# Windowed attention block with MLP and gated multi-kernel convolution

A Trainium2 kernel in raw Bass, and a series of changes to it. Each change is traced through the code, then its result is given.

The kernel runs five instruction streams, ordered only by named semaphores, over column groups of 512 (`G`). A prologue treats group 0. Each attention `step(g, nxt, prev, par)` then computes scores and weighted values for group `g`, the first normalisation and the query, key and value products for `nxt`, and the projection, residual and second normalisation for `prev`. For each normalisation the scalar engine writes a high part into `parts[:, 0, :]`, Pool (the vector engine for group 0's first normalisation) writes the remainder into `parts[:, 1, :]`, and the tensor engine multiplies both by `center_average` into PSUM. The PSUM banks `NORM`, `MISC0` and `MISC1` are each written two or three times within a step. Later stages run the MLP, a pointwise layer, gates and a convolution built from high and low weight parts.

## The inputs

The reference program's inputs, by name, type and shape:

~~~text
x: float32 [8, 64, 32, 32]
L0_conv_ln1_scale: float32 [64]
L0_conv_ln1_bias: float32 [64]
L0_conv_w_qkv: float32 [64, 192]
L0_conv_b_qkv: float32 [192]
L0_conv_w_proj: float32 [64, 64]
L0_conv_b_proj: float32 [64]
L0_conv_rel_bias_table: float32 [225, 8]
L0_conv_ln2_scale: float32 [64]
L0_conv_ln2_bias: float32 [64]
L0_conv_w_mlp1: float32 [64, 256]
L0_conv_b_mlp1: float32 [256]
L0_conv_w_mlp2: float32 [256, 64]
L0_conv_b_mlp2: float32 [64]
L1_conv_pw1_w: float32 [64, 64]
L1_conv_pw1_b: float32 [64]
L1_conv_fc1_w: float32 [128, 64]
L1_conv_fc1_b: float32 [128]
L1_conv_fc2_w: float32 [64, 128]
L1_conv_fc2_b: float32 [64]
L1_conv_off_w: float32 [6, 64]
L1_conv_off_b: float32 [6]
L1_conv_dw3: float32 [64, 1, 3, 3]
L1_conv_dw5: float32 [64, 1, 5, 5]
L1_conv_dw7: float32 [64, 1, 7, 7]
L1_conv_pw_w: float32 [64, 192]
L1_conv_pw_b: float32 [64]
~~~

## The kernel

This version passes the check below. Parts that the changes do not touch are left out, as marked.

~~~python
import numpy as np
import concourse.bass as bass
from concourse import mybir
from contextlib import ExitStack
B, C, H, W = 8, 64, 32, 32
WS, NH, HD = 8, 8, 8
NB4 = B // 2
PIX = H * W
COLS = NB4 * PIX
G = 512
NG = COLS // G
NW = G // (WS * WS)
T = WS * WS
HIDDEN = 4 * C
KS = C // 2
KERNELS = (3, 5, 7)
TAP = 7
PAD = TAP // 2
PATCH = WS * (2 * WS - 1)
PW = W + 2 * PAD
PIMG = PW * (H + 2 * PAD)
SHIFTS = 128 // KS
NKT = (TAP + 1) // SHIFTS * TAP
SIMG = PW * (PIMG // PW - (SHIFTS - 1))
NTAP = NKT * 2
GATES = ((0, NB4 // 2), (NB4 // 2, NB4 // 2))
EPS1 = 1e-5
SCALE = float(HD) ** -0.5
# ... lines 29 to 41 left out
_CONST = {
# ... lines 43 to 60 left out
NCONST = _n
_WEIGHTS = {"vec": 16, "proj_w": 128, "mlp2_w": 2 * C, "pw1_w": 128, "fc1_w": 2 * C, "fc2_w": C, "off_w": 6,
            "off_bias": 6, "fc2_bias": C, "fuse_w": 3 * C, "taps": 3 * NTAP}
_RAW = {"qkv": 3 * 128, "proj": 128, "mlp1": HIDDEN}
def _columns(sizes):
    at, n = {}, 0
    for name, size in sizes.items():
        at[name] = (n, n + size)
        n += size
    return at, n
_WAT, NWEIGHT = _columns(_WEIGHTS)
_RAT, NRAW = _columns(_RAW)
NFIRST = _AT["average"][1]
def _constants():
    return np.ascontiguousarray(np.concatenate([np.asarray(v, np.float32) for v in _CONST.values()], axis=1))
def conv_seq_kernel(nc, d, out):
    F32, F32R = mybir.dt.float32, mybir.dt.float32r
    ALU, ACT, AX = mybir.AluOpType, mybir.ActivationFunctionType, mybir.AxisListType
    ctx = ExitStack()
    with ctx:
        attention_memory = ExitStack()
        def sb(name, shape, dt=F32, stack=ctx):
            return stack.enter_context(nc.sbuf_tensor(name, shape, dt))
        def sem(name):
            return ctx.enter_context(nc.semaphore(name))
        consts = sb("consts", [128, NCONST])
        center_average = sb("center_average", [128, 2, 128], F32R)
        def const(name):
            a, b = _AT[name]
            return consts[:, a:b]
# ... lines 91 to 94 left out
        def weight(name):
            a, b = _WAT[name]
            return weights[:, a:b]
# ... lines 98 to 123 left out
        def at(name, shape, dt=F32):
            return sb(name, shape, dt, attention_memory)
# ... lines 126 to 169 left out
        psum = ctx.enter_context(nc.psum_tensor("psum", [128, 8, 512], F32))
        NORM, MISC0, MISC1, MAX0, PROB0, PV = 0, 1, 2, 3, 5, 7
        S = {n: sem(n) for n in (
# ... lines 173 to 183 left out
        def x_view(g, s):
            base = g * G + s * (G // 2)
            return x[:, bass.ds(base, G // 2)].rearrange("p (a w b) -> p w a b", a=WS, b=WS)
        def stripe(t, s):
            return t[:, s * (G // 2):(s + 1) * (G // 2)].rearrange("p (w a b) -> p w a b", a=WS, b=WS)
        def image_rows(part, n, b4, half):
            img = images[:, part, bass.ds(b4, 1), :].rearrange("p b (y x) -> p (b y) x", x=PW)
            return img[:, PAD + half * 16:PAD + half * 16 + 16, PAD:PAD + W]
        def taps_window(w, m):
            o = (TAP - KERNELS[m]) // 2
            w = w.rearrange("p (h x) (r o) -> p h (x r) o", h=NKT // TAP, r=2)
            return w[:, :, 2 * o:2 * (TAP - o), :]
        def factors(b4, bh, m):
            o = (TAP - KERNELS[m]) // 2
            shape = [128, NKT // TAP, 2 * KERNELS[m], C]
            tap = tap_w[:, m, bass.ds(2 * b4 + bh, 1), :]
            tap = tap.rearrange("p b (h x) -> p (b h) x", h=NKT // TAP)[:, :, 2 * o:2 * (TAP - o)]
            return tap.unsqueeze(3).to_broadcast(shape), fuse_w[:, m, :].unsqueeze(1).unsqueeze(1).to_broadcast(shape)
        GATE_STEPS, GATE_PE, GATE_ACT = 19, 3, 4
        def low_part(engine, whole, high, low):
            return engine.tensor_tensor(low, whole, high.bitcast(F32), ALU.subtract)
        def low_of_x(engine, n):
            for s in range(2):
                ins = low_part(engine, x_view(n, s), stripe(parts[:, 0, :], s), stripe(parts[:, 1, :], s))
            ins.then_inc(S["x_low"], 1)
        def low_of_square(engine):
            low_part(engine, square, parts[:, 0, :], parts[:, 1, :]).then_inc(S["square_low"], 1)
        block = ctx.enter_context(nc.Block())
        @block.sync
        def _(sp):
            def load_x(b4, columns, done):
                for bh in range(2):
                    sp.dma_start(x[bh * C:(bh + 1) * C, b4 * PIX + columns.start:b4 * PIX + columns.stop],
                                 d["x"][bh * NB4 + b4, :, columns]).then_inc(done, 16)
# ... lines 218 to 227 left out
            def copy_images(b4, bh):
                sp.wait_ge(S["po_images"], NB4 + 2 * b4 + 2)
                for r in range(SHIFTS):
                    src = images[bh * C:bh * C + KS, :, bass.ds(b4, 1), r * PW:r * PW + SIMG].rearrange("p l b f -> p (l b) f")
                    sp.dma_start(shifted[r * KS:(r + 1) * KS, bh, :, :].bitcast(F32), src.bitcast(F32)).then_inc(S[f"shift_in{bh}"], 16)
            def store(b4, bh):
                sp.wait_ge(S["dv_result"], 2 * b4 + bh + 1)
                sp.dma_start(out[bass.ds(bh * NB4 + b4, 1), :, :].rearrange("b c f -> (b c) f"),
                             x2[bh * C:(bh + 1) * C, bass.ds(b4 * PIX, PIX)]).then_inc(S["out_done"], 16)
            copy_images(0, 0)
            copy_images(0, 1)
# ... lines 239 to 247 left out
        def _(pool):
# ... lines 249 to 252 left out
            def q_head(n, par, s):
                if not (isinstance(n, int) and n < 2):
                    pool.wait_ge(S["pe_scores"], NW * (n - 1))
                pool.wait_ge(S["ac_q"], n + 1)
                shape = [128, NW // 2, NH, T]
# ... lines 258 to 262 left out
            def low_of_x1(c):
                pool.wait_ge(S["ac_x1"], c + 1)
                low_part(pool, x1[:, bass.ds(c * G, G)], parts[:, 0, :], parts[:, 1, :]).then_inc(S["x1_low"], 1)
            def low_of_square2(c):
                pool.wait_ge(S["ac_sq2"], c + 1)
                low_part(pool, square2, parts[:, 0, :], parts[:, 1, :]).then_inc(S["square2_low"], 1)
            def step(nxt, prev, par):
                if nxt is not None:
                    pool.wait_ge(S["ac_x"], nxt + 1)
                    low_of_x(pool, nxt)
                    pool.wait_ge(S["ac_sq"], nxt + 1)
                    low_of_square(pool)
                if prev is not None:
                    low_of_x1(prev)
                if nxt is not None:
                    q_head(nxt, 1 - par, 0)
                if prev is not None:
                    low_of_square2(prev)
                if nxt is not None:
                    q_head(nxt, 1 - par, 1)
# ... lines 283 to 291 left out
            low_of_square2(NG - 1)
            pool.wait_ge(S["pe_scores"], NW * NG)
            for b4 in range(NB4):
                for part in range(2):
# ... lines 296 to 299 left out
            def low_image(n, b4, half):
                pool.wait_ge(S["ac_relu"], n + 1)
                pool.tensor_tensor(image_rows(1, n, b4, half), relu_out[:, half, :].rearrange("p (y x) -> p y x", x=W),
                                   image_rows(0, n, b4, half).bitcast(F32), ALU.subtract).then_inc(S["po_images"], 1)
            def products(b4, bh):
                u = 2 * b4 + bh
                if u >= 2:
                    pool.wait_ge(S["low_weights"], u - 1)
                pool.tensor_tensor(taps_window(whole_w[:, bh], 2), *factors(b4, bh, 2), ALU.mult).then_inc(S["po_product"], 1)
                if u > 0:
                    pool.wait_ge(S["dv_whole"], u)
                pool.tensor_tensor(product3[:], *factors(b4, bh, 0), ALU.mult).then_inc(S["po_product"], 1)
            def low_weights(b4, bh):
                pool.wait_ge(S["ac_high"], 2 * b4 + bh + 1)
                pool.tensor_tensor(conv_w[bh][:, 1], whole_w[:, bh], conv_w[bh][:, 0].bitcast(F32), ALU.subtract
                                   ).then_inc(S["low_weights"], 1)
# ... lines 316 to 335 left out
        NBLOCKS, NZERO = 3, 6
        @block.scalar
        def _(act):
            act.dma_start(consts[:, 0:NFIRST], d["consts"][:, 0:NFIRST]).then_inc(S["center_in"], 16)
            act.dma_start(vec, d["weights"][:, 0:_WAT["vec"][1]]).then_inc(S["qkv_in"], 16)
            nqkv = _RAT["qkv"][1]
            act.dma_start(raw[:, 0:nqkv], d["raw"][:, 0:nqkv]).then_inc(S["qkv_in"], 16)
            act.dma_start(raw[:, nqkv:], d["raw"][:, nqkv:]).then_inc(S["raw_in"], 16)
            act.dma_start(weights[:, _WAT["vec"][1]:], d["weights"][:, _WAT["vec"][1]:]).then_inc(S["weights_in"], 16)
            def high_of_x(n):
                for s in range(2):
                    ins = act.copy(stripe(parts[:, 0, :], s), x_view(n, s))
                ins.then_inc(S["ac_x"], 1)
            def square_of_centered(n):
                act.wait_ge(S["pe_xc"], n + 1)
                act.activation(parts[:, 0, :], psum[:, NORM, :], ACT.Square)
                act.activation(square, psum[:, NORM, :], ACT.Square).then_inc(S["ac_sq"], 1)
            def inverse_deviation(n):
                act.wait_ge(S["pe_var"], n + 1)
                act.activation(logvar, psum[:, MISC0, :], ACT.Ln, bias=eps[:, 0:1]).then_inc(S["ac_log"], 1)
                act.wait_ge(S["ac_log"], n + 1)
                act.activation(rstd[:], logvar, ACT.Exp, scale=-0.5).then_inc(S["ac_rstd"], 1)
            def evacuate_qkv(n, par):
                act.wait_ge(S["pe_q"], n + 1)
                if not (isinstance(n, int) and n == 0):
                    act.wait_ge(S["po_qh"], 2 * n)
                act.activation(q[:], psum[:, MISC0, :], ACT.Identity, bias=q_bias[:, 0:1], scale=SCALE).then_inc(S["ac_q"], 1)
                act.wait_ge(S["pe_k"], n + 1)
                act.activation(k[:], psum[:, MISC1, :], ACT.Identity, bias=qkv_bias[:, 1:2]).then_inc(S["ac_k"], 1)
                act.wait_ge(S["pe_v"], n + 1)
                vb = v_blocks[:, par, :].rearrange("p (w two h e) -> p w two h e", two=2, h=NH, e=32)
                vp = psum[:, MAX0 + 1, :].rearrange("p (w b h e) -> p w b h e", b=2, h=NH, e=HD)
                for odd in range(2):
                    for bh in range(2):
                        act.copy(vb[bh * C:(bh + 1) * C, :, odd, :, bh * HD:(bh + 1) * HD],
                                 vp[odd * T:(odd + 1) * T, :, bh, :, :]).then_inc(S["ac_v"], 1)
            def exponentials(g, w):
                act.wait_ge(S["pe_scores"], NW * g + w + 1)
                act.activation(probs[:, w, :], psum[:, PROB0 + w % 2, :], ACT.Exp).then_inc(S["ac_probs"], 1)
            def evacuate_projection(c):
                act.wait_ge(S["pe_proj"], c + 1)
                act.activation(projected[:], psum[:, MISC1, :], ACT.Identity, bias=proj_bias[:, 0:1]).then_inc(S["ac_proj"], 1)
            def high_of_x1(c):
                act.wait_ge(S["dv_x1"], c + 1)
                act.copy(parts[:, 0, :], x1[:, bass.ds(c * G, G)]).then_inc(S["ac_x1"], 1)
            def square_of_centered2(c):
                act.wait_ge(S["pe_xc2"], c + 1)
                act.activation(parts[:, 0, :], psum[:, NORM, :], ACT.Square)
                act.activation(square2, psum[:, NORM, :], ACT.Square).then_inc(S["ac_sq2"], 1)
            def inverse_deviation2(c):
                act.wait_ge(S["pe_var2"], c + 1)
                act.activation(logvar2, psum[:, MISC1, :], ACT.Ln, bias=eps[:, 0:1]).then_inc(S["ac_log2"], 1)
                act.wait_ge(S["ac_log2"], c + 1)
                act.activation(rstd2[:], logvar2, ACT.Exp, scale=-0.5).then_inc(S["ac_rstd2"], 1)
            def step(g, nxt, prev, par):
                if nxt is not None:
                    high_of_x(nxt)
                    square_of_centered(nxt)
                exponentials(g, 0)
                exponentials(g, 1)
                if nxt is not None:
                    inverse_deviation(nxt)
                exponentials(g, 2)
                if prev is not None:
                    evacuate_projection(prev)
                exponentials(g, 3)
                if prev is not None:
                    high_of_x1(prev)
                if nxt is not None:
                    evacuate_qkv(nxt, 1 - par)
                exponentials(g, 4)
                if prev is not None:
                    square_of_centered2(prev)
                exponentials(g, 5)
                exponentials(g, 6)
                if prev is not None:
                    inverse_deviation2(prev)
                exponentials(g, 7)
            act.add_instruction(mybir.InstLoadActFuncSet(name=nc.get_next_instruction_name(), engine=mybir.EngineType.Activation, act_func_set_id=6))
            act.wait_ge(S["x_first"], 32)
            high_of_x(0)
            square_of_centered(0)
            act.wait_ge(S["eps_set"], 1)
            inverse_deviation(0)
            act.wait_ge(S["qkv_ready"], 1)
            act.wait_ge(S["zeroed"], NBLOCKS)
            evacuate_qkv(0, 0)
            act.wait_ge(S["x_rest"], 32 * NB4)
            act.wait_ge(S["weights_ready"], 1)
            step(0, 1, None, 0)
            with act.Fori(0, NG // 2 - 1) as i:
                step(2 * i + 1, 2 * i + 2, 2 * i, 1)
                step(2 * i + 2, 2 * i + 3, 2 * i + 1, 0)
            step(NG - 1, None, NG - 2, 1)
            def gelu(n, par, blocks=range(4)):
                for m in blocks:
                    act.wait_ge(S["pe_mlp1"], 4 * n + m + 1)
                    act.activation(hidden[:, par, m, :], psum[:, HIDDEN0 + m, :], ACT.Gelu,
                                   bias=mlp1_bias[:, m % 2:m % 2 + 1]).then_inc(S["ac_gelu"], 1)
            def evacuate_mlp(n, par):
                act.wait_ge(S["pe_mlp2"], n + 1)
                act.activation(mlp_out[:, par, :], psum[:, MLP, :], ACT.Identity, bias=vec[:, 8:9]).then_inc(S["ac_mlp"], 1)
            def relu(n, b4, half):
                act.wait_ge(S["pe_pw1"], n + 1)
                act.wait_ge(S["po_images"], n + NB4 - 1)
                bank = psum[:, PW1[half], :]
                act.activation(relu_out[:, half, :], bank, ACT.Relu, bias=vec[:, 9:10])
                act.activation(image_rows(0, n, b4, half), bank.rearrange("p (y x) -> p y x", x=W), ACT.Relu,
                               bias=vec[:, 9:10]).then_inc(S["ac_relu"], 1)
# ... lines 445 to 449 left out
                act.wait_ge(S["gate_dve"], k * GATE_STEPS + 6)
                act.activation(mem["offset"], mem["offset"], ACT.Tanh).then_inc(S["gate_act"], 1)
                act.wait_ge(S["gate_act"], k * GATE_ACT + 2)
                act.activation(mem["gain"], mem["offset"], ACT.Sigmoid).then_inc(S["gate_act"], 1)
                act.activation(mem["shift"], mem["offset"], ACT.Tanh).then_inc(S["gate_act"], 1)
            def high_weights(u, bh):
                act.wait_ge(S["dv_whole"], u + 1)
                if not (isinstance(u, int) and u < 2):
                    act.wait_ge(S["pe_conv"], u - 1)
                act.copy(conv_w[bh][:, 0], whole_w[:, bh]).then_inc(S["ac_high"], 1)
            gelu(0, 0)
            evacuate_projection(NG - 1)
            high_of_x1(NG - 1)
            act.wait_ge(S["pe_pv"], 2 * NG)
            gelu(1, 1, range(0, 2))
            square_of_centered2(NG - 1)
            gelu(1, 1, range(2, 4))
            inverse_deviation2(NG - 1)
            evacuate_mlp(0, 0)
            with act.Fori(0, NG // 2 - 2) as i:
                gelu(2 * i + 2, 0)
                evacuate_mlp(2 * i + 1, 1)
                relu(2 * i, i, 0)
                gelu(2 * i + 3, 1)
                evacuate_mlp(2 * i + 2, 0)
# ... lines 475 to 492 left out
        def _(pe):
            def over_channels(bank, which):
                for part in range(2):
                    ins = pe.matmul(psum[:, bank, :], center_average[:, which, :], parts[:, part, :], start=part == 0, stop=part == 1)
                return ins
            def centered(n):
                pe.wait_ge(S["x_low"], n + 1)
                over_channels(NORM, 0).then_inc(S["pe_xc"], 1)
            def variance(n, first=False):
                pe.wait_ge(S["square_low"], n + 1)
                if not first:
                    pe.wait_ge(S["dv_maxt"], n)
                over_channels(MISC0, 1).then_inc(S["pe_var"], 1)
            def qkv(n, first=False, second=False):
                pe.wait_ge(S["dv_normed"], n + 1)
                pe.matmul(psum[:, MISC0, :], qkv_w[:, 0, :], normed[:], start=True, stop=True).then_inc(S["pe_q"], 1)
                if not (first or second):
                    pe.wait_ge(S["ac_proj"], n - 1)
                pe.matmul(psum[:, MISC1, :], qkv_w[:, 1, :], normed[:], start=True, stop=True).then_inc(S["pe_k"], 1)
                if not first:
                    pe.wait_ge(S["dv_max"], NW * n)
                for m in range(4):
                    ins = pe.matmul(psum[:, MAX0 + 1, m * 128:(m + 1) * 128], normed[:, m * 128:(m + 1) * 128],
                                    qkv_w[:, 2, :], start=True, stop=True)
                ins.then_inc(S["pe_v"], 1)
            def scores_for_max(n, w):
                if w == 0:
                    pe.wait_ge(S["dv_qb"], n + 1)
                    pe.wait_ge(S["dv_kh"], n + 1)
                if w == 1:
                    pe.wait_ge(S["ac_v"], 4 * (n + 1))
                if w >= 2:
                    pe.wait_ge(S["dv_max"], NW * n + w - 1)
                pe.matmul(psum[:, MAX0 + w % 2, :], q_blocks[:, w, :], k_heads[:, w, :, :], start=True, stop=False)
                pe.matmul(psum[:, MAX0 + w % 2, :], reverse[:], rel[:, 0, :], start=False, stop=True).then_inc(S["pe_max"], 1)
            def transpose_maxima(n):
                pe.wait_ge(S["dv_max"], NW * (n + 1))
                pe.wait_ge(S["ac_q"], n + 1)
                pe.matmul(psum[0:C, MISC0, 0:128], maxima[:], const("ident"), start=True, stop=True).then_inc(S["pe_maxt"], 1)
            def scores(g, w, par):
                if w == 0:
                    pe.wait_ge(S["dv_kb"], g + 1)
                    pe.wait_ge(S["po_qh"], 2 * g + 1)
                    pe.wait_ge(S["dv_minus"], g + 1)
                if not (isinstance(g, int) and NW * g + w < 2):
                    pe.wait_ge(S["ac_probs"], NW * g + w - 1)
                if w == NW // 2:
                    pe.wait_ge(S["po_qh"], 2 * g + 2)
                bank = psum[:, PROB0 + w % 2, :]
                pe.matmul(bank, k_blocks[:, par, w, :], q_heads[:, par, w, :, :], start=True, stop=False)
                pe.matmul(bank, reverse[:], rel[:, 1, :], start=False, stop=False)
                pe.matmul(bank, pick[:, w, :], minus_max[:, :, :], start=False, stop=True).then_inc(S["pe_scores"], 1)
            def weighted_values(g, quad, par, between=None):
                pe.wait_ge(S["ac_probs"], NW * g + 4 * quad + 4)
                if not (isinstance(g, int) and g == 0 and quad == 0):
                    pe.wait_ge(S["dv_att"], 2 * g + quad)
                for j in range(4):
                    if j == 2 and between is not None:
                        between()
                    for hh in range(2):
                        for p in range(4):
                            w, head = 4 * quad + p, 4 * hh + j
                            at = (w * NH + head) * 32 - 16 * hh
                            pe.matmul(psum[32 * p:32 * p + 32, PV, j * T:(j + 1) * T], v_blocks[:, par, at:at + 32],
                                      probs[:, w, head * T:(head + 1) * T], start=hh == 0, stop=hh == 1)
                for hh in range(2):
                    for p in range(4):
                        w = 4 * quad + p
                        a = _AT["ones_by_head_half"][0] + 32 * hh
                        ins = pe.matmul(psum[32 * p:32 * p + 32, PV, 256:512], consts[:, a:a + 32],
                                        probs[:, w, hh * 256:(hh + 1) * 256], start=hh == 0, stop=hh == 1)
                ins.then_inc(S["pe_pv"], 1)
            def projection(c):
                pe.wait_ge(S["dv_att"], 2 * (c + 1))
                pe.matmul(psum[:, MISC1, :], proj_w, attended[:], start=True, stop=True).then_inc(S["pe_proj"], 1)
            def centered2(c):
                pe.wait_ge(S["x1_low"], c + 1)
                over_channels(NORM, 0).then_inc(S["pe_xc2"], 1)
            def variance2(c):
                pe.wait_ge(S["square2_low"], c + 1)
                if not (isinstance(c, int) and c >= NG - 2):
                    pe.wait_ge(S["ac_k"], c + 3)
                else:
                    pe.wait_ge(S["ac_proj"], c + 1)
                over_channels(MISC1, 1).then_inc(S["pe_var2"], 1)
            def step(g, nxt, prev, par):
                if nxt is not None:
                    centered(nxt)
                scores(g, 0, par)
                scores(g, 1, par)
                if nxt is not None:
                    variance(nxt)
                scores(g, 2, par)
                if prev is not None:
                    projection(prev)
                scores(g, 3, par)
                if nxt is not None:
                    qkv(nxt, second=isinstance(nxt, int) and nxt == 1)
                scores(g, 4, par)
                weighted_values(g, 0, par)
                if prev is not None:
                    centered2(prev)
                scores(g, 5, par)
                if nxt is not None:
                    for w in range(2):
                        scores_for_max(nxt, w)
                scores(g, 6, par)
                if prev is not None:
                    variance2(prev)
                if nxt is not None:
                    for w in range(2, 4):
                        scores_for_max(nxt, w)
                scores(g, 7, par)
                if nxt is not None:
                    for w in range(4, 8):
                        scores_for_max(nxt, w)
                weighted_values(g, 1, par, None if nxt is None else lambda: transpose_maxima(nxt))
            pe.wait_ge(S["dv_center"], 1)
            centered(0)
            pe.wait_ge(S["qkv_in"], 32)
            for m in range(3):
                ins = pe.matmul(psum[:, PV, m:m + 1], qkv_raw[:, m, :], vec[:, 1:2], start=True, stop=True)
            ins.then_inc(S["pe_qkv_bias"], 1)
            variance(0, first=True)
            pe.wait_ge(S["qkv_ready"], 1)
            qkv(0, first=True)
            pe.wait_ge(S["raw_in"], 16)
            for f in range(2):
                pe.matmul(psum[:, PV, 3 + f:4 + f], mlp1_raw[0:C, f * 128:(f + 1) * 128], vec[0:C, 3:4], start=True, stop=True)
            pe.matmul(psum[:, PV, 5:6], proj_raw, qkv_bias[:, 2:3], start=True, stop=True).then_inc(S["pe_biases"], 1)
            pe.wait_ge(S["rel_ready"], 1)
            for w in range(NW):
                scores_for_max(0, w)
            transpose_maxima(0)
            pe.wait_ge(S["weights_in"], 16)
            pe.wait_ge(S["weights_ready"], 1)
            pe.wait_ge(S["x_rest"], 32 * NB4)
            step(0, 1, None, 0)
            with pe.Fori(0, NG // 2 - 1) as i:
# ... lines 632 to 634 left out
            def mlp1(n, blocks=range(4)):
                pe.wait_ge(S["dv_normed2"], n + 1)
                for m in blocks:
                    bh, f = m // 2, m % 2
                    if not (isinstance(n, int) and n == 0):
                        pe.wait_ge(S["ac_gelu"], 4 * n + m - 3)
                    for part in range(2):
                        ins = pe.matmul(psum[:, HIDDEN0 + m, :], mlp1_w[:, part, f * 128:(f + 1) * 128],
                                        normed2[:, bh, bass.ds(n * G, G)], start=part == 0, stop=part == 1)
                    ins.then_inc(S["pe_mlp1"], 1)
            def mlp2(n, par):
# ... lines 646 to 654 left out
            def pointwise1(n, half):
                pe.wait_ge(S["dv_x2"], 2 * (n + 1))
                pe.matmul(psum[:, PW1[half], :], pw1_w, x2[:, bass.ds(n * G, G)], start=True, stop=True).then_inc(S["pe_pw1"], 1)
            def gate_means(k):
                mem, n = gates[k], 2 * GATES[k][1]
                pe.wait_ge(S["gate_dve"], k * GATE_STEPS + 3)
                pe.matmul(psum[:, GATE, 8:8 + 6 * n], ones, mem["off_products"].rearrange("p b t -> p (b t)"), start=True, stop=True)
                pe.matmul(psum[:, GATE, 0:n], fc1_w, gaps[:, 0, 2 * GATES[k][0]:2 * GATES[k][0] + n], start=True,
                          stop=True).then_inc(S["gate_pe"], 1)
            def gate_scores(k):
                mem, n = gates[k], 2 * GATES[k][1]
                pe.wait_ge(S["gate_dve"], k * GATE_STEPS + 4)
                pe.matmul(psum[0:n, GATE, 64:64 + C], mem["fc1_out"], fc2_w, start=True, stop=True).then_inc(S["gate_pe"], 1)
            def gate_spread(k):
                mem, n = gates[k], 2 * GATES[k][1]
                a = _AT["batch_of_row"][0]
                pe.wait_ge(S["gate_dve"], k * GATE_STEPS + 8)
                pe.matmul(psum[:, GATE, 128:128 + n * C], ones8[0:n, :], mem["diag"][0:n], start=True, stop=True)
                pe.matmul(psum[:, GATE, 0:n], mem["score_rep"][0:n], consts[0:n, a:a + n], start=True, stop=True).then_inc(S["gate_pe"], 1)
            mlp1(0)
            projection(NG - 1)
# ... lines 676 to 699 left out
            def convolve(b4, bh, tiles=range(NKT)):
                u = 2 * b4 + bh
                if tiles[0] == 0:
                    pe.wait_ge(S["low_weights"], u + 1)
                    pe.wait_ge(S[f"shift_in{bh}"], 16 * SHIFTS * (b4 + 1))
                    if not (isinstance(b4, int) and b4 == 0):
                        pe.wait_ge(S["dv_result"], u - 1)
                for t in tiles:
                    y, x0 = t // TAP * SHIFTS, t % TAP
                    for w_part, part in ((0, 0), (0, 1), (1, 0)):
                        img = shifted[:, bh, part, :].rearrange("p (y x) -> p y x", x=PW)
                        ins = pe.matmul(psum[:, CONV0 + bh, :], conv_w[bh][:, w_part, t, :], img[:, y:y + H - 1:2, x0:x0 + W],
                                        start=t == 0 and w_part + part == 0, stop=t == NKT - 1 and w_part == 1)
                if tiles[-1] == NKT - 1:
                    ins.then_inc(S["pe_conv"], 1)
# ... lines 715 to 717 left out
            gate_scores(1)
            convolve(0, 1, range(0, 7))
            gate_spread(1)
            convolve(0, 1, range(7, NKT))
            with pe.Fori(1, NB4) as b4:
                for bh in range(2):
                    convolve(b4, bh)
        @block.vector
        def _(dve):
            dve.memset(eps[:], EPS1).then_inc(S["eps_set"], 1)
            dve.wait_ge(S["center_in"], 16)
            dve.tensor_copy(center_average[:].rearrange("p m c -> p (m c)"), consts[:, 0:NFIRST]).then_inc(S["dv_center"], 1)
            dve.wait_ge(S["ac_x"], 1)
            low_of_x(dve, 0)
            dve.wait_ge(S["qkv_in"], 32)
            dve.tensor_scalar(qkv_w[:], qkv_raw, vec[:, 0:1], None, ALU.mult)
            dve.wait_ge(S["pe_qkv_bias"], 1)
            dve.tensor_tensor(qkv_bias[:], psum[:, PV, 0:3], vec[:, 4:7], ALU.add).then_inc(S["dv_qkv_bias"], 1)
            dve.wait_ge(S["dv_qkv_bias"], 1)
            dve.tensor_scalar(q_bias[:], qkv_bias[:, 0:1], SCALE, None, ALU.mult).then_inc(S["qkv_ready"], 1)
            def other_weights():
                dve.wait_ge(S["raw_in"], 16)
                dve.wait_ge(S["pe_biases"], 1)
                dve.tensor_scalar(mlp1_raw, mlp1_raw, vec[:, 2:3], None, ALU.mult).then_inc(S["dv_scaled"], 1)
                dve.wait_ge(S["dv_scaled"], 1)
                dve.tensor_copy(mlp1_w[:, 0, :], mlp1_raw).then_inc(S["dv_high"], 1)
# ... lines 744 to 747 left out
            def patches(n):
                return rel_raw[:, n, :, :].rearrange("p (a b) h -> p h a b", a=WS)[:, :, :, 0:WS]
            def split_bias():
                dve.wait_ge(S["rel_in"], 32)
                dve.wait_ge(S["consts_in"], 16)
                for n in range(2):
                    ins = dve.tensor_copy(rel[0:T, n, :].rearrange("p (h a b) -> p h a b", h=NH, a=WS), patches(n))
                ins.then_inc(S["dv_rel_high"], 1)
                dve.tensor_copy(reverse[:], const("reverse"))
                dve.tensor_tensor(pick[:], const("window_of_row").unsqueeze(2).to_broadcast([128, NW, 128]),
                                  const("same_half").unsqueeze(1).to_broadcast([128, NW, 128]), ALU.mult)
                dve.wait_ge(S["dv_rel_high"], 1)
                for n in range(2):
                    high = rel[0:T, n, :].bitcast(F32).rearrange("p (h a b) -> p h a b", h=NH, a=WS)
                    ins = dve.tensor_tensor(rel[T:128, n, :].rearrange("p (h a b) -> p h a b", h=NH, a=WS),
                                            patches(n), high, ALU.subtract)
                ins.then_inc(S["rel_ready"], 1)
            def normalise(n):
                dve.wait_ge(S["ac_rstd"], n + 1)
                dve.tensor_tensor(normed[:], psum[:, NORM, :], rstd[:], ALU.mult).then_inc(S["dv_normed"], 1)
            def q_block(n):
                dve.wait_ge(S["ac_q"], n + 1)
                for bh in range(2):
                    r = slice(bh * C, (bh + 1) * C)
                    ins = dve.tensor_copy(q_blocks[r, :, bh * T:(bh + 1) * T], q[r, :].rearrange("p (w t) -> p w t", t=T))
                ins.then_inc(S["dv_qb"], 1)
            def k_head(n):
                dve.wait_ge(S["ac_k"], n + 1)
                for h in range(NH):
                    a = _AT["head_of_channel"][0] + h
                    ins = dve.tensor_scalar(k_heads[:, :, h, :], k[:].rearrange("p (w t) -> p w t", t=T),
                                            consts[:, a:a + 1], None, ALU.mult)
                ins.then_inc(S["dv_kh"], 1)
            def k_block(n, par):
                for bh in range(2):
                    r = slice(bh * C, (bh + 1) * C)
                    ins = dve.tensor_copy(k_blocks[r, par, :, bh * T:(bh + 1) * T], k[r, :].rearrange("p (w t) -> p w t", t=T))
                ins.then_inc(S["dv_kb"], 1)
            def take_maximum(n, w):
                dve.wait_ge(S["pe_max"], NW * n + w + 1)
                dve.tensor_reduce(maxima[:, w * NH:(w + 1) * NH], psum[:, MAX0 + w % 2, :].rearrange("p (h t) -> p h t", t=T),
                                  AX.X, ALU.max).then_inc(S["dv_max"], 1)
            def spread_maxima(n):
                dve.wait_ge(S["pe_maxt"], n + 1)
                dve.tensor_scalar(maxima_t[0:C, :], psum[0:C, MISC0, 0:T], -1.0, None, ALU.mult)
                dve.tensor_scalar(maxima_t[C:128, :], psum[0:C, MISC0, T:2 * T], -1.0, None, ALU.mult).then_inc(S["dv_maxt"], 1)
                dve.wait_ge(S["dv_maxt"], n + 1)
                dve.tensor_tensor(minus_max[:], maxima_t[:].unsqueeze(1).to_broadcast([128, NH, T]),
                                  const("head_of_row").unsqueeze(2).to_broadcast([128, NH, T]), ALU.mult).then_inc(S["dv_minus"], 1)
            def divide_by_sums(g, quad):
                dve.wait_ge(S["pe_pv"], 2 * g + quad + 1)
                dve.reciprocal(inv_sum[:], psum[:, PV, 256:512]).then_inc(S["dv_inv"], 1)
                dve.wait_ge(S["dv_inv"], 2 * g + quad + 1)
                for j in range(4):
                    for p in range(4):
                        w = 4 * quad + p
                        ins = dve.tensor_tensor(attended[32 * j:32 * j + 32, w * T:(w + 1) * T],
                                                psum[32 * p:32 * p + 32, PV, j * T:(j + 1) * T],
                                                inv_sum[32 * p:32 * p + 32, j * T:(j + 1) * T], ALU.mult)
                ins.then_inc(S["dv_att"], 1)
            def add_residual(c):
                dve.wait_ge(S["ac_proj"], c + 1)
                for s in range(2):
                    o = x1[:, bass.ds(c * G + s * 256, 256)].rearrange("p (w a b) -> p w a b", a=WS, b=WS)
                    ins = dve.tensor_tensor(o, stripe(projected, s), x_view(c, s), ALU.add)
                ins.then_inc(S["dv_x1"], 1)
            def normalise2(c):
                dve.wait_ge(S["ac_rstd2"], c + 1)
                dve.tensor_tensor(rstd2[:], psum[:, NORM, :], rstd2[:], ALU.mult).then_inc(S["dv_whole2"], 1)
            def split_normed2(c):
                dve.wait_ge(S["dv_whole2"], c + 1)
                for bh in range(2):
                    r = slice(bh * C, (bh + 1) * C)
                    ins = dve.tensor_copy(normed2[r, bh, bass.ds(c * G, G)], rstd2[r, :])
                ins.then_inc(S["dv_high2"], 1)
                dve.wait_ge(S["dv_high2"], c + 1)
                for bh in range(2):
                    r, other = slice(bh * C, (bh + 1) * C), slice((1 - bh) * C, (2 - bh) * C)
                    ins = low_part(dve, rstd2[r, :], normed2[r, bh, bass.ds(c * G, G)], normed2[other, bh, bass.ds(c * G, G)])
                ins.then_inc(S["dv_normed2"], 1)
            def step(g, nxt, prev, par):
                if nxt is not None:
                    normalise(nxt)
                if prev is not None:
                    add_residual(prev)
                if nxt is not None:
                    q_block(nxt)
                    k_head(nxt)
                    k_block(nxt, 1 - par)
                divide_by_sums(g, 0)
                if nxt is not None:
                    for w in range(4):
                        take_maximum(nxt, w)
                if prev is not None:
                    normalise2(prev)
                if nxt is not None:
                    for w in range(4, NW):
                        take_maximum(nxt, w)
                    spread_maxima(nxt)
                if prev is not None:
                    split_normed2(prev)
                divide_by_sums(g, 1)
            split_bias()
            dve.wait_ge(S["ac_sq"], 1)
            low_of_square(dve)
            normalise(0)
            dve.wait_ge(S["zeroed"], NBLOCKS)
            q_block(0)
            k_head(0)
            other_weights()
            k_block(0, 0)
            for w in range(NW):
                take_maximum(0, w)
            spread_maxima(0)
            step(0, 1, None, 0)
            with dve.Fori(0, NG // 2 - 1) as i:
                step(2 * i + 1, 2 * i + 2, 2 * i, 1)
                step(2 * i + 2, 2 * i + 3, 2 * i + 1, 0)
            step(NG - 1, None, NG - 2, 1)
            add_residual(NG - 1)
            normalise2(NG - 1)
            split_normed2(NG - 1)
            def add_mlp(n, par):
                dve.wait_ge(S["ac_mlp"], n + 1)
                for s in range(2):
                    o = x2[:, bass.ds(n * G + s * 256, 256)].rearrange("p (a w b) -> p w a b", a=WS, b=WS)
                    i1 = x1[:, bass.ds(n * G + s * 256, 256)].rearrange("p (w a b) -> p w a b", a=WS, b=WS)
                    dve.tensor_tensor(o, stripe(mlp_out[:, par, :], s), i1, ALU.add).then_inc(S["dv_x2"], 1)
            def pool_image(n, b4, half):
                dve.wait_ge(S["ac_relu"], n + 1)
                dve.tensor_reduce(h_sum[:, bass.ds(n, 1)], psum[:, PW1[half], :], AX.X, ALU.add).then_inc(S["dv_hsum"], 1)
                dve.tensor_reduce(r_sum[:, bass.ds(n, 1)], relu_out[:, half, :], AX.X, ALU.add).then_inc(S["dv_rsum"], 1)
            def step_done(k, n):
                dve.wait_ge(S["gate_dve"], k * GATE_STEPS + n)
# ... lines 882 to 901 left out
            def gate_hidden(k):
                mem, n = gates[k], 2 * GATES[k][1]
                dve.wait_ge(S["gate_pe"], k * GATE_PE + 1)
                dve.tensor_scalar(mem["fc1_out"], psum[:, GATE, 0:n], vec[:, 13:14], 0.0, ALU.add, ALU.max).then_inc(S["gate_dve"], 1)
            def gate_scores(k):
                mem, n = gates[k], 2 * GATES[k][1]
                row = mem["score_row"][0:n]
                dve.wait_ge(S["gate_pe"], k * GATE_PE + 2)
                dve.tensor_tensor(row, psum[0:n, GATE, 64:64 + C], fc2_bias[0:n], ALU.add).then_inc(S["gate_dve"], 1)
                dve.tensor_tensor(mem["offset"], psum[:, GATE, 8:8 + 6 * n].rearrange("p (b t) -> p b t", t=6),
                                  off_bias.unsqueeze(1).to_broadcast([128, n, 6]), ALU.add).then_inc(S["gate_dve"], 1)
# ... lines 913 to 920 left out
            def gate_mask(k):
# ... lines 922 to 930 left out
                step_done(k, 10)
                dve.tensor_tensor(equal, equal, const("earlier").unsqueeze(1).to_broadcast([128, n, C]), ALU.mult).then_inc(S["gate_dve"], 1)
                step_done(k, 11)
                dve.tensor_tensor(greater, greater, equal, ALU.add).then_inc(S["gate_dve"], 1)
# ... lines 935 to 955 left out
            def product_of_5(b4, bh):
                dve.tensor_tensor(product5[:], *factors(b4, bh, 1), ALU.mult).then_inc(S["dv_product"], 1)
# ... lines 958 to 969 left out
            def low_weights(b4, bh):
                dve.wait_ge(S["ac_high"], 2 * b4 + bh + 1)
                dve.tensor_tensor(conv_w[bh][:, 1], whole_w[:, bh], conv_w[bh][:, 0].bitcast(F32), ALU.subtract
                                  ).then_inc(S["low_weights"], 1)
# ... lines 974 to 1022 left out
def _pack(sizes, parts):
    at, n = _columns(sizes)
    packed = np.zeros((128, n), np.float32)
    for name, blocks in parts.items():
        for row, column, v in blocks:
            v = v.reshape(len(v), -1)
            packed[row:row + v.shape[0], at[name][0] + column:at[name][0] + column + v.shape[1]] = v
    return packed
# ... lines 1031 to 1071 left out
def kernel(**inputs):
# ... lines 1073 to 1076 left out
    for name, v in _layout(inputs).items():
        v = np.ascontiguousarray(v)
        arrays[f"in_{name}"] = v
        args[name] = nc.dram_tensor(f"in_{name}", v.shape, mybir.dt.from_np(v.dtype), kind="ExternalInput").ap()
    out = nc.dram_tensor("out", (B, C, PIX), mybir.dt.float32, kind="ExternalOutput").ap()
# ... lines 1082 to 1085 left out
~~~

## The check

Each version is built for the chip and then run in the instruction-level simulator with its race detector on. The run must end, and the outputs must be finite and agree with the reference within bounds. A version can fail by a data race (a PSUM bank conflict among them), a semaphore race, a deadlock, NaN or inf, wrong values, a read of memory that it has not written, or a refusal by the build. The simulator fills memory that was never written with NaN and refuses most reads of bytes that still belong to an earlier tile.

## Change 1, to the kernel above

~~~diff
--- before.py
+++ after.py
@@ -407,9 +407,9 @@
                 if prev is not None:
                     square_of_centered2(prev)
                 exponentials(g, 5)
-                exponentials(g, 6)
                 if prev is not None:
                     inverse_deviation2(prev)
+                exponentials(g, 6)
                 exponentials(g, 7)
             act.add_instruction(mybir.InstLoadActFuncSet(name=nc.get_next_instruction_name(), engine=mybir.EngineType.Activation, act_func_set_id=6))
             act.wait_ge(S["x_first"], 32)
@@ -542,13 +542,11 @@
                 pe.matmul(bank, k_blocks[:, par, w, :], q_heads[:, par, w, :, :], start=True, stop=False)
                 pe.matmul(bank, reverse[:], rel[:, 1, :], start=False, stop=False)
                 pe.matmul(bank, pick[:, w, :], minus_max[:, :, :], start=False, stop=True).then_inc(S["pe_scores"], 1)
-            def weighted_values(g, quad, par, between=None):
+            def weighted_values(g, quad, par):
                 pe.wait_ge(S["ac_probs"], NW * g + 4 * quad + 4)
                 if not (isinstance(g, int) and g == 0 and quad == 0):
                     pe.wait_ge(S["dv_att"], 2 * g + quad)
                 for j in range(4):
-                    if j == 2 and between is not None:
-                        between()
                     for hh in range(2):
                         for p in range(4):
                             w, head = 4 * quad + p, 4 * hh + j
@@ -596,9 +594,9 @@
                 if nxt is not None:
                     for w in range(2):
                         scores_for_max(nxt, w)
-                scores(g, 6, par)
                 if prev is not None:
                     variance2(prev)
+                scores(g, 6, par)
                 if nxt is not None:
                     for w in range(2, 4):
                         scores_for_max(nxt, w)
@@ -606,7 +604,9 @@
                 if nxt is not None:
                     for w in range(4, 8):
                         scores_for_max(nxt, w)
-                weighted_values(g, 1, par, None if nxt is None else lambda: transpose_maxima(nxt))
+                weighted_values(g, 1, par)
+                if nxt is not None:
+                    transpose_maxima(nxt)
             pe.wait_ge(S["dv_center"], 1)
             centered(0)
             pe.wait_ge(S["qkv_in"], 32)
@@ -727,8 +727,6 @@
             dve.memset(eps[:], EPS1).then_inc(S["eps_set"], 1)
             dve.wait_ge(S["center_in"], 16)
             dve.tensor_copy(center_average[:].rearrange("p m c -> p (m c)"), consts[:, 0:NFIRST]).then_inc(S["dv_center"], 1)
-            dve.wait_ge(S["ac_x"], 1)
-            low_of_x(dve, 0)
             dve.wait_ge(S["qkv_in"], 32)
             dve.tensor_scalar(qkv_w[:], qkv_raw, vec[:, 0:1], None, ALU.mult)
             dve.wait_ge(S["pe_qkv_bias"], 1)
@@ -814,7 +812,6 @@
             def normalise2(c):
                 dve.wait_ge(S["ac_rstd2"], c + 1)
                 dve.tensor_tensor(rstd2[:], psum[:, NORM, :], rstd2[:], ALU.mult).then_inc(S["dv_whole2"], 1)
-            def split_normed2(c):
                 dve.wait_ge(S["dv_whole2"], c + 1)
                 for bh in range(2):
                     r = slice(bh * C, (bh + 1) * C)
@@ -836,17 +833,17 @@
                     k_block(nxt, 1 - par)
                 divide_by_sums(g, 0)
                 if nxt is not None:
-                    for w in range(4):
-                        take_maximum(nxt, w)
+                    take_maximum(nxt, 0)
+                    take_maximum(nxt, 1)
                 if prev is not None:
                     normalise2(prev)
                 if nxt is not None:
-                    for w in range(4, NW):
+                    for w in range(2, NW):
                         take_maximum(nxt, w)
                     spread_maxima(nxt)
-                if prev is not None:
-                    split_normed2(prev)
                 divide_by_sums(g, 1)
+            dve.wait_ge(S["ac_x"], 1)
+            low_of_x(dve, 0)
             split_bias()
             dve.wait_ge(S["ac_sq"], 1)
             low_of_square(dve)
@@ -866,7 +863,6 @@
             step(NG - 1, None, NG - 2, 1)
             add_residual(NG - 1)
             normalise2(NG - 1)
-            split_normed2(NG - 1)
             def add_mlp(n, par):
                 dve.wait_ge(S["ac_mlp"], n + 1)
                 for s in range(2):
~~~

The change moves `inverse_deviation2`, `variance2` and `transpose_maxima` within their steps, folds `split_normed2` into `normalise2` after two maxima, and moves `low_of_x(dve, 0)` down to just before `split_bias()`. Two things are to be checked: whether every wait ahead of the first `x_low` increment can be met without it, and whether `normalise2`'s wait on `ac_rstd2` is satisfiable after only `take_maximum` 0 and 1.

On the vector queue `low_of_x(dve, 0)` now stands behind `dve.wait_ge(S["pe_qkv_bias"], 1)`. The three bias matmuls that raise `pe_qkv_bias` follow `centered(0)` on the tensor queue, and `centered(0)` opens with `pe.wait_ge(S["x_low"], n + 1)`, a wait for 1 while the count is 0. Pool's `step` also raises `x_low`, but for group 1 it needs `ac_x` at 2. The scalar engine has given 1 through `high_of_x(0)` and then stops in `square_of_centered(0)` on `pe_xc` at 1, which `centered(0)` would raise. Vector waits for tensor, tensor for vector, scalar for tensor, and Pool for scalar. The circle is closed and the first `x_low` increment never comes.

At the second place, `take_maximum(nxt, 1)` needs `pe_max` at `8*nxt + 2`, and `scores_for_max` 0 and 1 precede `variance2(prev)`. `inverse_deviation2(prev)` follows `exponentials(g, 5)` and needs no later maximum. That wait can be met, but the engines stop in the prologue before any step.

Verdict: it deadlocks.

Result: the version deadlocked.

~~~text
DeadlockException: Deadlock detected!
simulate(): machine quiescent with 38 timeline(s) still parked — deadlock:
  core 0 I-194: parked on SemWait { wait: SyncWait { sync_type: semaphore, id: 143, ant_name: Some("ac_q"), wait_mode: sem_ge_imm, wait_value: Some(1), wait_reg: None }, receive_overhead_ns: 35 }
  core 0 I-196: parked on DeviceAcquire { device: Engine { engine: Pool, component: WAIT_STAGE }, role: OTHER, parts: DeviceParts { mask: 65535, mode: 0 } }
  core 0 I-198: parked on DeviceAcquire { device: Engine { engine: Pool, component: WAIT_STAGE }, role: OTHER, parts: DeviceParts { mask: 65535, mode: 0 } }
  core 0 I-199: parked on DeviceAcquire { device: Engine { engine: Pool, component: WAIT_STAGE }, role: OTHER, parts: DeviceParts { mask: 65535, mode: 0 } }
[cut]
~~~

## Change 2, to the kernel above

~~~diff
--- before.py
+++ after.py
@@ -407,9 +407,9 @@
                 if prev is not None:
                     square_of_centered2(prev)
                 exponentials(g, 5)
-                exponentials(g, 6)
                 if prev is not None:
                     inverse_deviation2(prev)
+                exponentials(g, 6)
                 exponentials(g, 7)
             act.add_instruction(mybir.InstLoadActFuncSet(name=nc.get_next_instruction_name(), engine=mybir.EngineType.Activation, act_func_set_id=6))
             act.wait_ge(S["x_first"], 32)
@@ -542,13 +542,11 @@
                 pe.matmul(bank, k_blocks[:, par, w, :], q_heads[:, par, w, :, :], start=True, stop=False)
                 pe.matmul(bank, reverse[:], rel[:, 1, :], start=False, stop=False)
                 pe.matmul(bank, pick[:, w, :], minus_max[:, :, :], start=False, stop=True).then_inc(S["pe_scores"], 1)
-            def weighted_values(g, quad, par, between=None):
+            def weighted_values(g, quad, par):
                 pe.wait_ge(S["ac_probs"], NW * g + 4 * quad + 4)
                 if not (isinstance(g, int) and g == 0 and quad == 0):
                     pe.wait_ge(S["dv_att"], 2 * g + quad)
                 for j in range(4):
-                    if j == 2 and between is not None:
-                        between()
                     for hh in range(2):
                         for p in range(4):
                             w, head = 4 * quad + p, 4 * hh + j
@@ -596,9 +594,9 @@
                 if nxt is not None:
                     for w in range(2):
                         scores_for_max(nxt, w)
-                scores(g, 6, par)
                 if prev is not None:
                     variance2(prev)
+                scores(g, 6, par)
                 if nxt is not None:
                     for w in range(2, 4):
                         scores_for_max(nxt, w)
@@ -606,7 +604,9 @@
                 if nxt is not None:
                     for w in range(4, 8):
                         scores_for_max(nxt, w)
-                weighted_values(g, 1, par, None if nxt is None else lambda: transpose_maxima(nxt))
+                weighted_values(g, 1, par)
+                if nxt is not None:
+                    transpose_maxima(nxt)
             pe.wait_ge(S["dv_center"], 1)
             centered(0)
             pe.wait_ge(S["qkv_in"], 32)
@@ -814,7 +814,6 @@
             def normalise2(c):
                 dve.wait_ge(S["ac_rstd2"], c + 1)
                 dve.tensor_tensor(rstd2[:], psum[:, NORM, :], rstd2[:], ALU.mult).then_inc(S["dv_whole2"], 1)
-            def split_normed2(c):
                 dve.wait_ge(S["dv_whole2"], c + 1)
                 for bh in range(2):
                     r = slice(bh * C, (bh + 1) * C)
@@ -836,17 +835,17 @@
                     k_block(nxt, 1 - par)
                 divide_by_sums(g, 0)
                 if nxt is not None:
-                    for w in range(4):
-                        take_maximum(nxt, w)
+                    take_maximum(nxt, 0)
+                    take_maximum(nxt, 1)
                 if prev is not None:
                     normalise2(prev)
                 if nxt is not None:
-                    for w in range(4, NW):
+                    for w in range(2, NW):
                         take_maximum(nxt, w)
                     spread_maxima(nxt)
-                if prev is not None:
-                    split_normed2(prev)
                 divide_by_sums(g, 1)
+            dve.wait_ge(S["ac_x"], 1)
+            low_of_x(dve, 0)
             split_bias()
             dve.wait_ge(S["ac_sq"], 1)
             low_of_square(dve)
@@ -866,7 +865,6 @@
             step(NG - 1, None, NG - 2, 1)
             add_residual(NG - 1)
             normalise2(NG - 1)
-            split_normed2(NG - 1)
             def add_mlp(n, par):
                 dve.wait_ge(S["ac_mlp"], n + 1)
                 for s in range(2):
~~~

The change reorders the second normalisation and `transpose_maxima` within the steps, folds `split_normed2` into `normalise2`, and adds a call of `low_of_x(dve, 0)` before `split_bias()`. Two things are to be checked: whether `normalise2` placed after `take_maximum` 1 gets `ac_rstd2` without a circular wait, and whether each count of `x_low` that `centered` awaits stands for that group's finished write of `parts[:, 1, :]`.

In a step the tensor queue issues `scores_for_max(nxt, 0)` and `scores_for_max(nxt, 1)`, then `variance2(prev)`. `take_maximum(nxt, 1)` needs `pe_max` at `8*nxt + 2`, already issued. `inverse_deviation2(prev)` needs `pe_var2` and sits behind `exponentials(g, 5)`, whose scores precede `variance2`. No link needs a third maximum, so `normalise2` gets `ac_rstd2`.

The vector queue now runs `low_of_x(dve, 0)` twice. `pe_xc` at 1 releases `act.activation(parts[:, 0, :], psum[:, NORM, :], ACT.Square)` as soon as `centered(0)` is done. The second call reads that same `parts[:, 0, :]`. The counts of other compute engines awaited ahead of it are `ac_x` at 1, met since `high_of_x(0)`, and the earlier `pe_qkv_bias`, which proves only that `centered(0)` and the bias matmuls finished. The vector engine awaits `ac_sq` only after `split_bias()`. The scalar write and the vector read are therefore unordered: a data race.

The second call also raises `x_low` to 2, which would satisfy `centered(1)` without group 1's low part. That wait lies in `step(0, 1, None, 0)`, after the prologue where the race occurs.

Verdict: it fails with a data race.

Result: the version failed with a data race.

~~~text
RaceCondition: Single-core race (core 0)
READ(parts) without proper synchronization with prior op WRITE(parts) which is Activation instruction #8, but this READ is only synchronized with Activation instructions through #7.
Prior Instruction I-413 : ACT Activation wait:S[pe_xc]>=1 out=[dt.float32r@parts_set:[[1024, 128], [1, 512]]] in=[dt.float32@psum_set:[[4096, 128], [1, 512]], 0, 1, 0] func=ActivationFunctionType.Square 
Current Instruction I-2091 : DVE TensorTensor wait:S[ac_x]>=1 out=[dt.float32r@parts_set+512:[[1024, 128], [1, 256]]] in=[dt.float32@x_set:[[4096, 128], [8, 4], [32, 8], [1, 8]], dt.float32@parts_set:[[1024, 128], [1, 256]]] op=AluOpType.subtract 
~~~

## Change 3, to the kernel above

~~~diff
--- before.py
+++ after.py
@@ -407,9 +407,9 @@
                 if prev is not None:
                     square_of_centered2(prev)
                 exponentials(g, 5)
-                exponentials(g, 6)
                 if prev is not None:
                     inverse_deviation2(prev)
+                exponentials(g, 6)
                 exponentials(g, 7)
             act.add_instruction(mybir.InstLoadActFuncSet(name=nc.get_next_instruction_name(), engine=mybir.EngineType.Activation, act_func_set_id=6))
             act.wait_ge(S["x_first"], 32)
@@ -542,13 +542,11 @@
                 pe.matmul(bank, k_blocks[:, par, w, :], q_heads[:, par, w, :, :], start=True, stop=False)
                 pe.matmul(bank, reverse[:], rel[:, 1, :], start=False, stop=False)
                 pe.matmul(bank, pick[:, w, :], minus_max[:, :, :], start=False, stop=True).then_inc(S["pe_scores"], 1)
-            def weighted_values(g, quad, par, between=None):
+            def weighted_values(g, quad, par):
                 pe.wait_ge(S["ac_probs"], NW * g + 4 * quad + 4)
                 if not (isinstance(g, int) and g == 0 and quad == 0):
                     pe.wait_ge(S["dv_att"], 2 * g + quad)
                 for j in range(4):
-                    if j == 2 and between is not None:
-                        between()
                     for hh in range(2):
                         for p in range(4):
                             w, head = 4 * quad + p, 4 * hh + j
@@ -566,15 +564,15 @@
                 pe.wait_ge(S["dv_att"], 2 * (c + 1))
                 pe.matmul(psum[:, MISC1, :], proj_w, attended[:], start=True, stop=True).then_inc(S["pe_proj"], 1)
             def centered2(c):
-                pe.wait_ge(S["x1_low"], c + 1)
-                over_channels(NORM, 0).then_inc(S["pe_xc2"], 1)
+                pe.wait_ge(S["dv_x1"], c + 1)
+                pe.matmul(psum[:, NORM, :], const("center"), x1[:, bass.ds(c * G, G)], start=True, stop=True).then_inc(S["pe_xc2"], 1)
             def variance2(c):
-                pe.wait_ge(S["square2_low"], c + 1)
+                pe.wait_ge(S["ac_sq2"], c + 1)
                 if not (isinstance(c, int) and c >= NG - 2):
                     pe.wait_ge(S["ac_k"], c + 3)
                 else:
                     pe.wait_ge(S["ac_proj"], c + 1)
-                over_channels(MISC1, 1).then_inc(S["pe_var2"], 1)
+                pe.matmul(psum[:, MISC1, :], const("average"), square2, start=True, stop=True).then_inc(S["pe_var2"], 1)
             def step(g, nxt, prev, par):
                 if nxt is not None:
                     centered(nxt)
@@ -593,12 +591,12 @@
                 if prev is not None:
                     centered2(prev)
                 scores(g, 5, par)
+                if prev is not None:
+                    variance2(prev)
                 if nxt is not None:
                     for w in range(2):
                         scores_for_max(nxt, w)
                 scores(g, 6, par)
-                if prev is not None:
-                    variance2(prev)
                 if nxt is not None:
                     for w in range(2, 4):
                         scores_for_max(nxt, w)
@@ -606,7 +604,9 @@
                 if nxt is not None:
                     for w in range(4, 8):
                         scores_for_max(nxt, w)
-                weighted_values(g, 1, par, None if nxt is None else lambda: transpose_maxima(nxt))
+                weighted_values(g, 1, par)
+                if nxt is not None:
+                    transpose_maxima(nxt)
             pe.wait_ge(S["dv_center"], 1)
             centered(0)
             pe.wait_ge(S["qkv_in"], 32)
@@ -814,7 +814,6 @@
             def normalise2(c):
                 dve.wait_ge(S["ac_rstd2"], c + 1)
                 dve.tensor_tensor(rstd2[:], psum[:, NORM, :], rstd2[:], ALU.mult).then_inc(S["dv_whole2"], 1)
-            def split_normed2(c):
                 dve.wait_ge(S["dv_whole2"], c + 1)
                 for bh in range(2):
                     r = slice(bh * C, (bh + 1) * C)
@@ -836,16 +835,14 @@
                     k_block(nxt, 1 - par)
                 divide_by_sums(g, 0)
                 if nxt is not None:
-                    for w in range(4):
-                        take_maximum(nxt, w)
+                    take_maximum(nxt, 0)
+                    take_maximum(nxt, 1)
                 if prev is not None:
                     normalise2(prev)
                 if nxt is not None:
-                    for w in range(4, NW):
+                    for w in range(2, NW):
                         take_maximum(nxt, w)
                     spread_maxima(nxt)
-                if prev is not None:
-                    split_normed2(prev)
                 divide_by_sums(g, 1)
             split_bias()
             dve.wait_ge(S["ac_sq"], 1)
@@ -866,7 +863,6 @@
             step(NG - 1, None, NG - 2, 1)
             add_residual(NG - 1)
             normalise2(NG - 1)
-            split_normed2(NG - 1)
             def add_mlp(n, par):
                 dve.wait_ge(S["ac_mlp"], n + 1)
                 for s in range(2):
~~~

The change makes `centered2` and `variance2` multiply `x1` and `square2` by the constants directly after `dv_x1` and `ac_sq2`, and reorders the second normalisation and `transpose_maxima` within the steps. Two things are to be checked: whether scalar writes of `parts[:, 0, :]` stay ordered after the Pool reads in `low_of_x1` and `low_of_square2`, and whether `variance2` before `scores_for_max` finds `MISC1` already evacuated.

In a loop step the scalar engine runs `high_of_x1(prev)`, which writes `parts[:, 0, :]` and raises `ac_x1`; Pool's `low_of_x1` then reads those bytes and raises `x1_low`. The scalar engine next writes them in `square_of_centered2(prev)`, behind `act.wait_ge(S["pe_xc2"], c + 1)`. `centered2` itself now waits only for `dv_x1`, the same event that started `high_of_x1`, before it raises `pe_xc2`. The newest Pool work of this step that the scalar queue is ordered behind is `low_of_square(pool)`, through `square_low` and `pe_var`, and `low_of_x1` comes after it on Pool. The Square can overwrite `parts[:, 0, :]` during Pool's read: a data race.

`variance2` likewise awaits `ac_sq2`, so `pe_var2` no longer proves that `low_of_square2` has read `parts[:, 0, :]` before the next step's `high_of_x`. That exposure comes later than the Square.

`MISC1` is safe: `variance2` keeps `ac_k` at `c + 3`, raised when the scalar engine has read the key result, and `ac_proj` at `c + 1` when no next group exists.

Verdict: it fails with a data race.

Result: the version failed with a data race.

~~~text
RaceCondition: Single-core race (core 0)
WRITE(parts) without proper synchronization with prior op READ(parts) which is Pool instruction #21, but this WRITE is only synchronized with Pool instructions through #20.
Prior Instruction I-237 :  PL TensorTensor out=[dt.float32r@parts_set+512:[[1024, 128], [1, 512]]] in=[dt.float32@x1_set:R[Pool_tmp_242][[4096, 128], [1, 512]], dt.float32@parts_set:[[1024, 128], [1, 512]]] op=AluOpType.subtract  update:S[x1_low]++1
Current Instruction I-547 : ACT Activation wait:S[pe_xc2]>=R[Activation_tmp_496] out=[dt.float32r@parts_set:[[1024, 128], [1, 512]]] in=[dt.float32@psum_set:[[4096, 128], [1, 512]], 0, 1, 0] func=ActivationFunctionType.Square 
~~~

## Change 4, to the kernel above

~~~diff
--- before.py
+++ after.py
@@ -407,9 +407,9 @@
                 if prev is not None:
                     square_of_centered2(prev)
                 exponentials(g, 5)
-                exponentials(g, 6)
                 if prev is not None:
                     inverse_deviation2(prev)
+                exponentials(g, 6)
                 exponentials(g, 7)
             act.add_instruction(mybir.InstLoadActFuncSet(name=nc.get_next_instruction_name(), engine=mybir.EngineType.Activation, act_func_set_id=6))
             act.wait_ge(S["x_first"], 32)
@@ -542,13 +542,11 @@
                 pe.matmul(bank, k_blocks[:, par, w, :], q_heads[:, par, w, :, :], start=True, stop=False)
                 pe.matmul(bank, reverse[:], rel[:, 1, :], start=False, stop=False)
                 pe.matmul(bank, pick[:, w, :], minus_max[:, :, :], start=False, stop=True).then_inc(S["pe_scores"], 1)
-            def weighted_values(g, quad, par, between=None):
+            def weighted_values(g, quad, par):
                 pe.wait_ge(S["ac_probs"], NW * g + 4 * quad + 4)
                 if not (isinstance(g, int) and g == 0 and quad == 0):
                     pe.wait_ge(S["dv_att"], 2 * g + quad)
                 for j in range(4):
-                    if j == 2 and between is not None:
-                        between()
                     for hh in range(2):
                         for p in range(4):
                             w, head = 4 * quad + p, 4 * hh + j
@@ -596,9 +594,9 @@
                 if nxt is not None:
                     for w in range(2):
                         scores_for_max(nxt, w)
-                scores(g, 6, par)
                 if prev is not None:
                     variance2(prev)
+                scores(g, 6, par)
                 if nxt is not None:
                     for w in range(2, 4):
                         scores_for_max(nxt, w)
@@ -606,7 +604,9 @@
                 if nxt is not None:
                     for w in range(4, 8):
                         scores_for_max(nxt, w)
-                weighted_values(g, 1, par, None if nxt is None else lambda: transpose_maxima(nxt))
+                weighted_values(g, 1, par)
+                if nxt is not None:
+                    transpose_maxima(nxt)
             pe.wait_ge(S["dv_center"], 1)
             centered(0)
             pe.wait_ge(S["qkv_in"], 32)
@@ -814,7 +814,6 @@
             def normalise2(c):
                 dve.wait_ge(S["ac_rstd2"], c + 1)
                 dve.tensor_tensor(rstd2[:], psum[:, NORM, :], rstd2[:], ALU.mult).then_inc(S["dv_whole2"], 1)
-            def split_normed2(c):
                 dve.wait_ge(S["dv_whole2"], c + 1)
                 for bh in range(2):
                     r = slice(bh * C, (bh + 1) * C)
@@ -836,16 +835,14 @@
                     k_block(nxt, 1 - par)
                 divide_by_sums(g, 0)
                 if nxt is not None:
-                    for w in range(4):
-                        take_maximum(nxt, w)
+                    take_maximum(nxt, 0)
+                    take_maximum(nxt, 1)
                 if prev is not None:
                     normalise2(prev)
                 if nxt is not None:
-                    for w in range(4, NW):
+                    for w in range(2, NW):
                         take_maximum(nxt, w)
                     spread_maxima(nxt)
-                if prev is not None:
-                    split_normed2(prev)
                 divide_by_sums(g, 1)
             split_bias()
             dve.wait_ge(S["ac_sq"], 1)
@@ -866,7 +863,6 @@
             step(NG - 1, None, NG - 2, 1)
             add_residual(NG - 1)
             normalise2(NG - 1)
-            split_normed2(NG - 1)
             def add_mlp(n, par):
                 dve.wait_ge(S["ac_mlp"], n + 1)
                 for s in range(2):
~~~

The change puts `inverse_deviation2` and `variance2` before the sixth-index `exponentials` and `scores`, runs `transpose_maxima` after `weighted_values`, and folds `split_normed2` into `normalise2` after two maxima. Two things are to be checked: whether the waits from `variance2` through `ac_rstd2` to `take_maximum` form no cycle, and whether `normalise2` finishes reading `psum[:, NORM, :]` before the next `centered` overwrites it.

The tensor queue issues `scores(g, 5, par)`, `scores_for_max` 0 and 1, then `variance2(prev)`. Its `square2_low` comes from Pool after `square_of_centered2(prev)`, which precedes `exponentials(g, 5)`; its `ac_k` at `c + 3` comes from `evacuate_qkv(nxt, 1 - par)`, earlier still. `inverse_deviation2(prev)` therefore gets `pe_var2` before `exponentials(g, 6)`. Of the maxima, `normalise2` has only those up to `pe_max` at `8*nxt + 2` before it, and `scores_for_max` 2 and 3 need `dv_max` at `8*nxt + 1` and `8*nxt + 2`, also taken before it. `weighted_values(g, 1, par)` needs `dv_att` at `2*g + 1` from `divide_by_sums(g, 0)`, ahead of `spread_maxima`. No wait points forward, so there is no cycle.

`normalise2` reads `psum[:, NORM, :]` and raises `dv_whole2`, and the vector engine then waits for `dv_whole2` at `c + 1`. Maxima 2 to 7 lie behind that wait. `transpose_maxima(nxt)` waits for `dv_max` at `8*(nxt + 1)`, all eight, and the following step's `centered` comes after it on the tensor queue. The read is finished before the overwrite.

Verdict: it passes the check.

Result: the version passed the check.

## Change 5, to the kernel above

~~~diff
--- before.py
+++ after.py
@@ -574,7 +574,7 @@
                     pe.wait_ge(S["ac_k"], c + 3)
                 else:
                     pe.wait_ge(S["ac_proj"], c + 1)
-                over_channels(MISC1, 1).then_inc(S["pe_var2"], 1)
+                pe.matmul(psum[:, MISC1, :], const("average"), square2, start=True, stop=True).then_inc(S["pe_var2"], 1)
             def step(g, nxt, prev, par):
                 if nxt is not None:
                     centered(nxt)
@@ -593,12 +593,12 @@
                 if prev is not None:
                     centered2(prev)
                 scores(g, 5, par)
+                if prev is not None:
+                    variance2(prev)
                 if nxt is not None:
                     for w in range(2):
                         scores_for_max(nxt, w)
                 scores(g, 6, par)
-                if prev is not None:
-                    variance2(prev)
                 if nxt is not None:
                     for w in range(2, 4):
                         scores_for_max(nxt, w)
@@ -606,8 +606,11 @@
                 if nxt is not None:
                     for w in range(4, 8):
                         scores_for_max(nxt, w)
-                weighted_values(g, 1, par, None if nxt is None else lambda: transpose_maxima(nxt))
-            pe.wait_ge(S["dv_center"], 1)
+                weighted_values(g, 1, par)
+                if nxt is not None:
+                    transpose_maxima(nxt)
+            pe.wait_ge(S["center_in"], 16)
+            pe.wait_ge(S["x_first"], 32)
             centered(0)
             pe.wait_ge(S["qkv_in"], 32)
             for m in range(3):
~~~

The change makes `variance2` multiply `square2` by `const("average")` ahead of `scores_for_max`, runs `transpose_maxima` after `weighted_values`, and replaces the wait on `dv_center` with waits on `center_in` and `x_first`. Two things are to be checked: whether `center_average` is complete before `centered(0)` reads it, and whether `square2` and `parts` are overwritten only after their last readers, now that `variance2` skips `parts`.

The vector queue copies `center_average`, waits for `ac_x`, and issues the two subtractions of `low_of_x(dve, 0)`; the second raises `x_low`. The Trainium skill's PSUM page calls the vector queue strict FIFO and says that an attached increment fires on completion, and its VectorE page says that one intervening op clears a stale tail for the engine's own reads; the first subtraction stands between. `centered(0)` still waits for `x_low` at 1, so the copy is complete when it reads. `dv_center` merely loses its waiter.

`variance2(c)` still waits for `square2_low` at `c + 1`, so Pool has read `square2` and `parts[:, 0, :]` before the matmul reads `square2`. The next `square2` write needs `pe_xc2` at `c + 2`, raised by `centered2(c + 1)`, which follows `variance2(c)` on the tensor queue; the skill's TensorE page says matmuls complete in program order. The next scalar write of `parts[:, 0, :]` follows `inverse_deviation2(c)`, which waits for `pe_var2` at `c + 1`, hence for Pool's read. After `centered2`'s read, Pool next rewrites `parts[:, 1, :]` in `low_of_square2`, behind `ac_sq2`, which follows that read through `pe_xc2`; no matmul reads that result any more. Every overwrite comes after the last reader. The wait on `center_in` also covers `const("average")`, which ends at `NFIRST`. `variance2` keeps its waits on `ac_k` and `ac_proj`, so `MISC1` is evacuated, and what it awaits comes from work ahead of `exponentials(g, 5)`, so its earlier place closes no cycle.

Verdict: it passes the check.

Result: the version passed the check.
